# A change to a kernel

A Trainium2 kernel in raw Bass. Each change is traced through the code before it is run; then its result is given, and at the end why.

## The inputs

The reference program's inputs, by name, type and shape:

~~~text
L0_attn_x: float32 [4, 1024, 128]
L0_attn_w_qkv: float32 [384, 128]
L0_attn_b_qkv: float32 [384]
L0_attn_w_lepe: float32 [128, 1, 3]
L0_attn_b_lepe: float32 [128]
L0_ffn_g_shared: float32 [128]
L0_ffn_W1_s: float32 [2, 128, 512]
L0_ffn_b1_s: float32 [2, 512]
L0_ffn_W2_s: float32 [2, 512, 128]
L0_ffn_b2_s: float32 [2, 128]
L0_ffn_g_routed: float32 [128]
L0_ffn_W1_r: float32 [8, 128, 512]
L0_ffn_b1_r: float32 [8, 512]
L0_ffn_W2_r: float32 [8, 512, 128]
L0_ffn_b2_r: float32 [8, 128]
L0_ffn_centroids: float32 [128, 8]
~~~

## The kernel

This version passes the check below. Parts that the changes do not touch are left out, as marked.

~~~python
import concourse.bass as bass
from concourse import mybir
from contextlib import ExitStack
P = 128
C = 128
B, T = 4, 1024
NTOK = B * T
TILES = NTOK // P
BT = T // P
H, D = 16, 8
HG, J = 4, 4
GF = J * D
HID = 512
HT = HID // P
ES, ER = 2, 8
E = ES + ER
CH = 512
NCH = NTOK // CH
CT = CH // P
SCALE = float(D) ** -0.5
# ... lines 21 to 26 left out
AX = mybir.AxisListType
def wait_apart(eng, sem, value, passed):
    eng.wait_ge(sem, value)
    eng.sem_inc(passed, 1)
class Chain:
    def __init__(self, eng, sem, base=0, passed=None):
        self.eng, self.sem, self.base, self.n, self.passed = eng, sem, base, 0, passed
    def did(self, ins):
        ins.then_inc(self.sem, 1)
        self.n += 1
        return ins
    def settle(self, apart=False):
        self.eng.wait_ge(self.sem, self.base + self.n)
        if apart:
            self.eng.sem_inc(self.passed, 1)
def prologue(nc, keep, ffn, io, psum):
    QT = BT
    STEPS = 4
    with ExitStack() as ctx:
        def sb(name, shape, dt=F32):
            return ctx.enter_context(nc.sbuf_tensor(name, shape, dt))
        def sem(name):
            return ctx.enter_context(nc.semaphore(name))
# ... lines 50 to 82 left out
        passed = sem("p_passed")
# ... lines 84 to 90 left out
        own = sem("p_own")
# ... lines 92 to 101 left out
        xnT_out = sem("p_xnT_out")
        xrT_full = sem("p_xrT_full")
        xrT_out = sem("p_xrT_out")
# ... lines 105 to 114 left out
        def _(sp):
            x_v = io["x"].rearrange("b (t p) c -> b p t c", p=P)
            for i in range(2):
                sp.dma_start(x_q[i][:, :, :], x_v[i, :, :, :]).then_inc(x_in[i], 16)
                if i == 0:
                    sp.dma_start(ident[:, :], io["ident"]).then_inc(const_in, 16)
                    sp.dma_start(gains[:, :], io["gains"]).then_inc(const_in, 16)
                    sp.dma_start(cent[:, :], io["cent"]).then_inc(const_in, 16)
                    sp.dma_start(rank[:, :, :], io["rank"]).then_inc(const_in, 16)
            sp.dma_start(w1_in[0][:, :], io["w1"][:, 0, :]).then_inc(w1_ld[0], 16)
            sp.dma_start(w1_in[1][:, :], io["w1"][:, 1, :]).then_inc(w1_ld[1], 16)
            for i in range(2):
                sp.wait_ge(xn_ok, QT * (i + 1))
                sp.dma_start(x_q[i][:, :, :], x_v[2 + i, :, :, :]).then_inc(x_in[i], 16)
            with sp.Fori(1, E // 2) as pair:
                for i in range(2):
                    wait_apart(sp, w1_used, pair * 2 + i - 1, passed)
                    sp.dma_start(w1_in[i][:, :], io["w1"][:, bass.ds(pair * 2 + i, 1), :]
                                 .rearrange("p a n -> p (a n)")).then_inc(w1_ld[i], 16)
            sp.wait_ge(gateT_ok, 1)
            for h in range(2):
                sp.dma_start(io["gate_scratch"][h * P:(h + 1) * P, :], gateT[:, h, :]).then_inc(gateT_st, 16)
            sp.wait_ge(gateT_st, 32)
        @block.gpsimd
        def _(pool):
            for i in range(2):
                pool.dma_start(w2_in[i][:, :], io["w2"][:, i, :]).then_inc(w2_ld[i], 16)
            def split_pair(pair, more):
                for i in range(2):
# ... lines 144 to 146 left out
                    wait_apart(pool, w2_ld[i], 16 * (pair + 1), passed)
# ... lines 148 to 150 left out
                    if more:
                        wait_apart(pool, w2_used, e + 1, passed)
                        pool.dma_start(w2_in[i][:, :], io["w2"][:, bass.ds(e + 2, 1), :]
                                       .rearrange("p a n -> p (a n)")).then_inc(w2_ld[i], 16)
            with pool.Fori(0, E // 2 - 1) as pair:
                split_pair(pair, True)
# ... lines 157 to 162 stand in the diff
                    own_steps = Chain(dve, own, b * STEPS, passed)
                    dve.wait_ge(x_in[i], 16 * (pair + 1))
                    for t in range(QT):
                        last = nc.vector.bn_stats(st[:, t, :], x_q[i][:, t, :])
                    own_steps.did(last)
                    own_steps.settle(apart=True)
                    for t in range(QT):
                        last = nc.vector.bn_aggr(mv[:, t, :], st[:, t, :])
                    own_steps.did(last)
# ... lines 172 to 190 left out
                    for h in range(2):
# ... lines 192 to 195 left out
                        nc.vector.tensor_tensor(ffn["xrl"][:, cols], tr_r[h][:, :],
                                                ffn["xrh"][:, cols].bitcast(F32), ALU.subtract).then_inc(xrT_out, 1)
# ... lines 198 to 219 left out
            for k in range(2):
                src = score if k == 0 else left
                r.did(nc.vector.reduce_max(best[:, :], src[:, :, :], axis=AX.X))
                r.settle()
                r.did(nc.vector.tensor_tensor(hit[:, :, :], src[:, :, :], wide(best[:, :]), ALU.is_ge))
# ... lines 225 to 227 left out
                r.did(nc.vector.reduce_max(best[:, :], hit[:, :, :], axis=AX.X))
# ... lines 229 to 239 left out
            nc.vector.tensor_tensor(gate[:, :, :], gate[:, :, :], wide(rtotal[:, :]), ALU.mult).then_inc(gate_ok, 1)
            dve.wait_ge(gateT_full, 2)
# ... lines 242 to 247 stand in the diff
                    act.wait_ge(var_ok, b + 1)
                    nc.scalar.activation(sd[:, :], var_eps[:, :], ACT.Sqrt).then_inc(sd_ok, 1)
# ... lines 250 to 255 left out
                    for h in range(2):
                        act.wait_ge(xnT_full, 2 * b + h + 1 + 4)
                        nc.scalar.activation(xnT[:, bass.ds(b * T + h * CH, CH)], tr_n[h][:, :],
                                             ACT.Copy).then_inc(xnT_out, 1)
            act.wait_ge(logit_ok, 1)
            nc.scalar.activation(th[:, :, :], logit[:, 0:TILES * ER].rearrange("p (t e) -> p t e", e=ER),
                                 ACT.Tanh, scale=0.5).then_inc(th_ok, 1)
        @block.tensor
        def _(pe):
            pe.wait_ge(const_in, 64)
            pe.sem_inc(xnT_full, 4)
            with pe.Fori(0, B // 2) as pair:
                for i in range(2):
# ... lines 269 to 287 stand in the diff
            last.then_inc(logit_ok, 1)
            pe.wait_ge(gate_ok, 1)
# ... lines 290 to 293 left out
def experts(nc, keep, ffn, io, psum):
    NQ = E * HT
    NY = 1 + ER
    LAG = 3
    HB = 4
    TAIL_AT, CONV_AT = 10, 22
    with ExitStack() as ctx:
        def sb(name, shape, dt=F32):
            return ctx.enter_context(nc.sbuf_tensor(name, shape, dt))
        def sem(name):
            return ctx.enter_context(nc.semaphore(name))
# ... lines 305 to 326 left out
        passed = sem("f_passed")
# ... lines 328 to 337 left out
        pool_own = sem("f_pool_own")
        tail_ok = sem("f_tail_ok")
        aux_full = sem("f_aux_full")
# ... lines 341 to 343 left out
        rest_st = sem("f_rest_st")
# ... lines 345 to 347 left out
        conv_ok = sem("f_conv_ok")
# ... lines 349 to 359 left out
        def _(sp):
            for dst, src in ((b1, "b1"), (b2, "b2"), (wv, "wv"), (cols, "cols")):
                sp.dma_start(dst[:, :], io[src]).then_inc(const_in, 16)
            gate_v = io["gate_scratch"].rearrange("(c t e) n -> c e t n", t=CT, e=ER)
            x_v = io["x"].rearrange("b (h t p) c -> (b h) p t c", p=P, t=CT)
            rest_v = io["rest_scratch"].rearrange("(c t p) n -> c p t n", p=P, t=CT)
            def load_x(c):
                sp.dma_start(x_c[:, :, :], x_v[bass.ds(c, 1), :, :, :].rearrange("a p t c -> p (a t) c"))\
                  .then_inc(x_c_in, 16)
            def store_rest(c):
                wait_apart(sp, rest_ok, c + 1, passed)
                sp.dma_start(rest_v[bass.ds(c, 1), :, :, :].rearrange("a p t c -> p (a t) c"), rest[:, :, :])\
                  .then_inc(rest_st, 16)
            def body(c, par, tail):
                for y in range(1, NY):
                    wait_apart(sp, y_out, c * NY + (y if y <= 2 else y + 1), passed)
                    src = gate_v[bass.ds(c, 1), y - 1, :, :]
                    sp.dma_start(gates[gate_slot(y)][:, :].rearrange("p (t n) -> p t n", n=P),
                                 src.broadcast_to([P, CT, P])).then_inc(gates_in[gate_slot(y)], 16)
# ... lines 379 to 391 stand in the diff
                toks = bass.ds(c * CH, CH)
                m = slice(ht * P, (ht + 1) * P)
                bank = hid_ps[q % HB]
                pe.wait_ge(gelu_ok, c * NQ + q + 1)
                nc.tensor.matmul(bank[:, :], ffn["w1h"][:, e, m], ffn["xrh"][:, toks], start=True, stop=False)
                nc.tensor.matmul(bank[:, :], ffn["w1h"][:, e, m], ffn["xrl"][:, toks], start=False, stop=False)
                nc.tensor.matmul(bank[:, :], ffn["w1l"][:, e, m], ffn["xrh"][:, toks], start=False, stop=True)\
                  .then_inc(hid_full, 1)
            def down(c, par, q):
                e, ht = q // HT, q % HT
                y = max(0, e - ES + 1)
                first, last = q in (0, *range(ES * HT, NQ, HT)), ht == HT - 1 and e >= ES - 1
                bank = y_ps[(par + y) % 2]
                m = slice(ht * P, (ht + 1) * P)
# ... lines 406 to 412 left out
            def tail_transposes(c):
                pe.wait_ge(tail_ok, c + 1)
                pe.wait_ge(v_ok, 2 * (c // 2) + 2)
                for bank, src in ((aux[0], silu_g), (aux[1], lepe_g)):
                    for t in range(CT):
                        last = nc.tensor.transpose(bank[:, t * P:(t + 1) * P], src[:, t * P:(t + 1) * P], ident[:, :])
                    last.then_inc(aux_full, 1)
            def v_product(b, after):
                pe.wait_ge(silu_out, after)
                pe.wait_ge(rest_ok, after)
# ... lines 423 to 436 left out
            tail_transposes(NCH - 1)
        @block.scalar
        def _(act):
            act.sem_inc(gelu_ok, HB)
            act.wait_ge(const_in, 64)
            def tanh_part(c, par):
# ... lines 443 to 449 stand in the diff
                for q in range(NQ):
                    act.wait_ge(hid_full, c * NQ + q + 1)
# ... lines 452 to 456 left out
                    if q == TAIL_AT + 1 and tail:
                        silu_part(c - 1)
# ... lines 459 to 465 stand in the diff
            tanh_part(NCH - 1, 1)
            silu_part(NCH - 1)
        @block.vector
# ... lines 469 to 474 stand in the diff
            nc.vector.tensor_tensor(b2s[:, :], b2[:, 0:1], b2[:, 1:2], ALU.add).then_inc(ready, 1)
            dve.wait_ge(ready, 2)
# ... lines 477 to 483 left out
            def output(c, par, y):
                dve.wait_ge(down_ok, c * NQ + (ES + y) * HT + HB)
                bank = y_ps[(par + y) % 2]
                if y == 0:
                    nc.vector.scalar_tensor_tensor(acc[par][:, :], bank[:, :], b2s[:, 0:1],
                                                   xnT[:, bass.ds(c * CH, CH)], ALU.add, ALU.add)\
# ... lines 490 to 493 left out
                if y > 2 or not (type(c) is int and c == 0):
                    dve.wait_ge(acc_ok, c * ER + y - 2)
# ... lines 496 to 504 stand in the diff
                dve.wait_ge(v_ok, 2 * b + 2)
                dve.wait_ge(tail_ok, tails)
# ... lines 507 to 512 left out
                nc.vector.scalar_tensor_tensor(lepe[:, :], v_pad[:, 2:T + 2], cols[:, 2:3], lepe[:, :],
                                               ALU.mult, ALU.add).then_inc(conv_ok, 1)
# ... lines 515 to 526 left out
            rest_part(NCH - 1)
        @block.gpsimd
        def _(pool):
# ... lines 530 to 534 left out
            def tail_part(c, par):
                wait_apart(pool, tanh_ok, c + 1, passed)
# ... lines 537 to 547 stand in the diff
                if tail:
# ... lines 549 to 552 left out
            tail_part(NCH - 1, 1)
def attention(nc, keep, io, psum):
    N = B * HG
    KT = T // P
# ... lines 557 to 570 stand in the diff
        def sem(name):
            return ctx.enter_context(nc.semaphore(name))
# ... lines 573 to 576 left out
        cosine = sb("cosine", [P, KT, D // 2])
        sine = sb("sine", [P, KT, D // 2])
        pre = sb("pre", [P, KT, W])
        expd = sb("expd", [P, KT, 2 * GF])
        feat = sb("feat", [P, KT, 2 * J, D])
        rope = [sb(f"rope{i}", [P, KT, 2 * J, D // 2]) for i in range(4)]
        turned = sb("turned", [P, KT, 2 * J, D])
        stage = [sb(f"stage{i}", [P, KT, 2 * J, ROWS], F32R) for i in range(2)]
        v_raw = [sb(f"v_raw{i}", [P, KT, J, D]) for i in range(2)]
        v_st = [sb(f"v_st{i}", [P, KT, J, ROWS]) for i in range(2)]
        k_raw = [sb(f"k_raw{i}", [P, T], F32R) for i in range(2)]
        q_raw = [sb(f"q_raw{i}", [P, T], F32R) for i in range(2)]
# ... lines 589 to 603 stand in the diff
        passed = sem("a_passed")
# ... lines 605 to 610 left out
        pool_own = sem("a_pool_own")
        front_ok = sem("a_front_ok")
        raw_ok = sem("a_raw_ok")
        qmask_in = [sem(f"a_qmask_in{i}") for i in range(2)]
# ... lines 615 to 620 stand in the diff
        s_full = sem("a_s_full")
        exp_ok = sem("a_exp_ok")
        pv_ok = sem("a_pv_ok")
        pv_out = sem("a_pv_out")
        rsum_ok = sem("a_rsum_ok")
        attn_ok = sem("a_attn_ok")
        res_ok = sem("a_res_ok")
# ... lines 628 to 630 left out
        block = ctx.enter_context(nc.Block())
        def items(eng, body):
            for n in (-2, -1, 0):
                body(n, n % 2)
# ... lines 635 to 652 stand in the diff
            if f:
                out += [(AT_QKV[h], "qkv", h) for h in range(2)]
            if a:
                out += [(AT_SHIFT1, "shift", 1)]
            if a:
                out += [(SLOTS // 2 + 5, "out", 0)]
            if m:
# ... lines 660 to 667 stand in the diff
        @block.sync
        def _(sp):
            for dst, src in ((w_all, "wqkv"), (bias, "bqkv"), (cosine, "cosine"), (sine, "sine")):
                sp.dma_start(dst[:, :, :], io[src]).then_inc(const_in, 16)
            rest_v = io["rest_scratch"].rearrange("(b t p) (g f) -> p b g t f", p=P, t=KT, f=GF)
            out_v = io["out"].rearrange("b (h t p) (g f) -> p b g h t f", p=P, t=CT, f=GF)
            def body(n, par):
# ... lines 675 to 681 stand in the diff
                if m:
                    wait_apart(sp, raw_ok, 4 * (n + 2), passed)
                    if a:
                        sp.wait_ge(s_full, SLOTS * n)
# ... lines 686 to 705 stand in the diff
            items(sp, body)
            for h in range(2):
# ... lines 708 to 713 stand in the diff
            pool.wait_ge(const_in, 64)
            def front(f, par, base):
                own = Chain(pool, pool_own, base, passed)
                if not (type(f) is int and f < 2):
                    wait_apart(pool, pre_ok, 2 * (f - 1), passed)
                nc.gpsimd.tensor_copy(x_cur[par][:, :], xnT[:, bass.ds((f // HG) * T, T)]).then_inc(cur_ok, 1)
                nc.gpsimd.tensor_copy(w_cur[par][:, :], w_all[:, bass.ds(f % HG, 1), :]
                                      .rearrange("p a n -> p (a n)")).then_inc(cur_ok, 1)
                pool.wait_ge(exp_f_ok, f + 1)
                wait_apart(pool, pre_ok, 2 * (f + 1), passed)
                qk = pre[:, :, 0:2 * GF]
                flat = feat[:, :, :, :].rearrange("p t j d -> p t (j d)")
                own.did(nc.gpsimd.tensor_scalar(flat, qk, 0.0, None, ALU.max))
                own.did(nc.gpsimd.tensor_scalar(expd[:, :, :], expd[:, :, :], 1.0, None, ALU.min))
                nc.gpsimd.tensor_copy(v_raw[par][:, :, :, :].rearrange("p t j d -> p t (j d)"),
                                      pre[:, :, 2 * GF:W]).then_inc(front_ok, 1)
                own.settle()
                own.did(nc.gpsimd.tensor_tensor(flat, flat, expd[:, :, :], ALU.add))
                own.settle()
                cos_w = cosine[:, :, :].rearrange("p t (a d) -> p t a d", a=1).broadcast_to([P, KT, 2 * J, D // 2])
                sin_w = sine[:, :, :].rearrange("p t (a d) -> p t a d", a=1).broadcast_to([P, KT, 2 * J, D // 2])
                even, odd = feat[:, :, :, 0:D:2], feat[:, :, :, 1:D:2]
                for dst, src, table in ((0, even, cos_w), (1, odd, sin_w), (2, even, sin_w), (3, odd, cos_w)):
                    own.did(nc.gpsimd.tensor_tensor(rope[dst][:, :, :, :], src, table, ALU.mult))
                own.settle()
                own.did(nc.gpsimd.tensor_tensor(turned[:, :, :, 0:D:2], rope[0][:, :, :, :], rope[1][:, :, :, :],
                                                ALU.subtract))
                own.did(nc.gpsimd.tensor_tensor(turned[:, :, :, 1:D:2], rope[2][:, :, :, :], rope[3][:, :, :, :],
                                                ALU.add))
                own.settle(apart=True)
                if not (type(f) is int and f < 2):
                    wait_apart(pool, q_sh_ok, 2 * (f - 1), passed)
                st = stage[par]
                own.did(nc.gpsimd.tensor_copy(st[:, :, :, HI0:D].rearrange("p t j d -> p (t j) d"),
                                              turned[:, :, :, :].rearrange("p t j d -> p (t j) d")))
                own.did(nc.gpsimd.tensor_copy(st[:, :, 0:J, THIRD:THIRD + D], turned[:, :, 0:J, :]))
                own.did(nc.gpsimd.tensor_copy(st[:, :, J:2 * J, SECOND:SECOND + D], turned[:, :, J:2 * J, :]))
                own.settle()
                nc.gpsimd.tensor_tensor(st[:, :, 0:J, SECOND:SECOND + D], turned[:, :, 0:J, :],
                                        st[:, :, 0:J, HI0:D].bitcast(F32), ALU.subtract).then_inc(front_ok, 1)
                nc.gpsimd.tensor_tensor(st[:, :, J:2 * J, THIRD:THIRD + D], turned[:, :, J:2 * J, :],
                                        st[:, :, J:2 * J, HI0:D].bitcast(F32), ALU.subtract).then_inc(front_ok, 1)
# ... lines 756 to 764 stand in the diff
                own.did(nc.gpsimd.tensor_tensor(stage[par][:, ts, 0:J, SHIFT + 1:SHIFT + 2], src,
                                                hi.bitcast(F32), ALU.subtract))
                own.settle()
                pool.sem_inc(shift_ok, 1)
                assert own.n == POOL_MAX
            def values(m, par):
                if not (type(m) is int and m < 2):
                    pool.wait_ge(pv_ok, GROUPS * (m - 1) + 2)
                wait_apart(pool, front_ok, 3 * m + 1, passed)
                nc.gpsimd.tensor_copy(v_st[par][:, :, :, 0:D].rearrange("p t j d -> p (t j) d"),
                                      v_raw[par][:, :, :, :].rearrange("p t j d -> p (t j) d")).then_inc(v_st_ok, 1)
            def combine(n, par, h, base):
                own = Chain(pool, pool_own, base, passed)
                pool.wait_ge(attn_ok, 2 * n + h + 1)
                pool.wait_ge(rest_in[par], 16 * (n // 2 + 1))
                if not (type(n) is int and n == 0):
                    pool.wait_ge(res_st[h], 16 * n)
                a_v = attn[h][:, :, :, :].rearrange("p t j d -> p t (j d)")
                gate = silu_t[:, bass.ds((n // HG) * KT + h * CT, CT), bass.ds((n % HG) * GF, GF)]
                own.did(nc.gpsimd.tensor_tensor(result[h][:, :, :], a_v, gate, ALU.mult))
# ... lines 785 to 798 stand in the diff
                if f:
                    front(n + 2, par, base)
                    base = base + POOL_FRONT
                if m:
                    values(n + 1, 1 - par)
                if a:
                    combine(n, par, 0, base)
                    base = base + POOL_OUT
# ... lines 807 to 814 stand in the diff
            pe.wait_ge(ready, 5)
            pe.sem_inc(pv_ok, 2)
            def score(n, par, s):
                qh, kt, j = s // (KT * J), s // J % KT, s % J
                if s == 0:
                    pe.wait_ge(kmask_in[par], 16 * J * (n // 2 + 1))
# ... lines 821 to 827 stand in the diff
                if g == 0:
# ... lines 829 to 850 stand in the diff
                        pe.wait_ge(cur_ok, 2 * (n + 3))
                    if kind in "kq":
                        pe.wait_ge(front_ok, 3 * (n + 3))
# ... lines 854 to 860 stand in the diff
                        if kind == "qkv":
                            last = nc.tensor.matmul(bank[:, t * W:(t + 1) * W], x_cur[par][:, tile * P:(tile + 1) * P],
                                                    w_cur[par][:, :], start=True, stop=True)
                            continue
                        if kind == "out":
                            src = pv_sb[:, t * P:(t + 1) * P]
                        else:
                            st = stage[par if kind != "shift" or part == 1 else 1 - par]
                            heads = slice(J, 2 * J) if kind == "k" else slice(0, J)
                            src = st[:, tile, heads, :].rearrange("p j r -> p (j r)").bitcast(F32)
                        last = nc.tensor.transpose(bank[:, t * P:(t + 1) * P], src, ident[:, :])
# ... lines 872 to 897 stand in the diff
                    if kind == "qkv" and part == 1:
                        act.wait_ge(pre_ok, 2 * (n + 3))
                        nc.scalar.activation(expd[:, :, :], pre[:, :, 0:2 * GF], ACT.Exp).then_inc(exp_f_ok, 1)
                    if kind in ("k", "q", "shift"):
                        act.wait_ge(round_full, r + 1)
# ... lines 903 to 909 stand in the diff
                        nc.scalar.activation(dst[:, part * CH:(part + 1) * CH], bank[:, :], ACT.Copy)\
                          .then_inc(q_sh_ok if kind == "shift" else raw_ok, 1)
                        done = (2 * (n + (part == 0)) + part + 1) if kind == "shift" \
                            else 4 * (n + 2) + 2 * (kind == "q") + part + 1
                        act.wait_ge(q_sh_ok if kind == "shift" else raw_ok, done)
# ... lines 915 to 928 stand in the diff
                nc.vector.memset(stage[i][:, :, :, SHIFT:ROWS].bitcast(F32), 0.0).then_inc(ready, 1)
            nc.vector.memset(q_mask[0][:, :, :].bitcast(F32), 0.0)
            for i in range(2):
                nc.vector.memset(k_mask[i][:, :, :].bitcast(F32), 0.0)
            dve.wait_ge(ready, 3)
            for i in range(2):
# ... lines 935 to 945 stand in the diff
                        dve.wait_ge(round_full, r + 1)
                        f = n + 2
                        if part == 0 and not (type(n) is int and n < -1):
                            dve.wait_ge(front_ok, 3 * f)
                        wide = bias[:, bass.ds(f % HG, 1), :].broadcast_to([P, CT, W])
                        nc.vector.tensor_tensor(pre[:, part * CT:(part + 1) * CT, :],
                                                bank[:, 0:CT * W].rearrange("p (t w) -> p t w", w=W),
                                                wide, ALU.add).then_inc(pre_ok, 1)
                        dve.wait_ge(pre_ok, 2 * f + part + 1)
                        dve.sem_inc(round_free, 1)
                    if kind == "out":
# ... lines 957 to 980 stand in the diff
    with ExitStack() as ctx:
        keep = {
            "ident": ctx.enter_context(nc.sbuf_tensor("ident", [P, P], F32)),
            "xnT": ctx.enter_context(nc.sbuf_tensor("xnT", [P, NTOK], F32)),
            "silu_t": ctx.enter_context(nc.sbuf_tensor("silu_t", [P, TILES, C], F32)),
# ... lines 986 to 988 left out
        with ExitStack() as c2:
            psum = [c2.enter_context(nc.psum_tensor(f"ps{i}", [P, 512], F32)) for i in range(8)]
            ffn = {k: c2.enter_context(nc.sbuf_tensor(k, [P, NTOK], F32R)) for k in ("xrh", "xrl")}
            ffn |= {k: c2.enter_context(nc.sbuf_tensor(k, [P, E, HID], F32R)) for k in ("w1h", "w1l", "w2h", "w2l")}
# ... lines 993 to 1001 stand in the diff
    import concourse.bacc as bacc
# ... lines 1003 to 1042 left out
~~~

## The check

Each version is built for the chip and then run in the instruction-level simulator with its race detector on. The run must end, and the outputs must be finite and agree with the reference within bounds. A version can fail by a data race, a semaphore race, a deadlock, NaN or inf, wrong values, a read of memory that it has not written, or a refusal by the build. The simulator fills memory that was never written with NaN and refuses most reads of bytes that still belong to an earlier tile.

## Change 1, to the kernel above

~~~diff
--- before.py
+++ after.py
@@ -157,6 +157,7 @@
             split_pair(E // 2 - 1, False)
         @block.vector
         def _(dve):
+            dve.sem_inc(xrT_out, 2)
             with dve.Fori(0, B // 2) as pair:
                 for i in range(2):
                     b = pair * 2 + i
@@ -242,6 +243,7 @@
             nc.vector.tensor_copy(gateT[:, :, :].rearrange("p h n -> p (h n)"), tr_g[:, 0:2 * P]).then_inc(gateT_ok, 1)
         @block.scalar
         def _(act):
+            act.sem_inc(xnT_out, 2)
             with act.Fori(0, B // 2) as pair:
                 for i in range(2):
                     b = pair * 2 + i
@@ -269,19 +271,19 @@
                     b = pair * 2 + i
                     for h in range(2):
                         pe.wait_ge(xn_ok, QT * b + 4 * (h + 1))
-                        pe.wait_ge(xnT_out, 2 * b)
+                        pe.wait_ge(xnT_out, 2 * b + 2)
                         for k in range(4):
                             last = nc.tensor.transpose(tr_n[h][:, k * P:(k + 1) * P], xn_q[i][:, 4 * h + k, :],
                                                        ident[:, :])
                         last.then_inc(xnT_full, 1)
                     for h in range(2):
                         pe.wait_ge(xr_ok, QT * b + 4 * (h + 1))
-                        pe.wait_ge(xrT_out, 2 * b)
+                        pe.wait_ge(xrT_out, 2 * b + 2)
                         for k in range(4):
                             last = nc.tensor.transpose(tr_r[h][:, k * P:(k + 1) * P], xr_q[i][:, 4 * h + k, :],
                                                        ident[:, :])
                         last.then_inc(xrT_full, 1)
-            pe.wait_ge(xnT_out, 2 * B)
+            pe.wait_ge(xnT_out, 2 * B + 2)
             for t in range(TILES):
                 last = nc.tensor.matmul(logit[:, t * ER:(t + 1) * ER], xnT[:, t * P:(t + 1) * P], cent[:, :],
                                         start=True, stop=True)
@@ -379,13 +381,15 @@
                     if y == 4 and tail:
                         store_rest(c - 1)
                         load_x(c)
+            sp.sem_inc(rest_st, 16)
             load_x(0)
             chunks(sp, body)
             store_rest(NCH - 1)
-            sp.wait_ge(rest_st, 16 * NCH)
+            sp.wait_ge(rest_st, 16 * (NCH + 1))
         @block.tensor
         def _(pe):
             pe.sem_inc(down_ok, HB)
+            pe.sem_inc(aux_full, 2)
             pe.wait_ge(const_in, 64)
             def up(c, q):
                 e, ht = q // HT, q % HT
@@ -443,7 +447,7 @@
                 act.wait_ge(acc_ok, (c + 1) * ER)
                 nc.scalar.activation(tanh_g[:, :], acc[par][:, :], ACT.Tanh, scale=0.5).then_inc(tanh_ok, 1)
             def silu_part(c):
-                act.wait_ge(aux_full, 2 * c + 1)
+                act.wait_ge(aux_full, 2 * c + 1 + 2)
                 nc.scalar.activation(silu_t[:, bass.ds(c * CT, CT), :],
                                      aux[0][:, :].rearrange("p (t n) -> p t n", n=P), ACT.Copy).then_inc(silu_out, 1)
             def body(c, par, tail):
@@ -459,7 +463,7 @@
                     if q == CONV_AT + 1 and par == 0:
                         for h in range(2):
                             act.wait_ge(v_full, c + h + 1)
-                            act.wait_ge(conv_ok, c // 2)
+                            act.wait_ge(conv_ok, c // 2 + 1)
                             nc.scalar.activation(v_pad[:, 1 + h * CH:1 + (h + 1) * CH], aux[h][:, :],
                                                  ACT.Identity, bias=cols[:, 4:5]).then_inc(v_ok, 1)
             chunks(act, body)
@@ -469,6 +473,7 @@
         def _(dve):
             dve.sem_inc(split_ok, 2)
             dve.sem_inc(y_out, 2)
+            dve.sem_inc(conv_ok, 1)
             nc.vector.memset(v_pad[:, 0:1], 0.0)
             nc.vector.memset(v_pad[:, T + 1:T + 2], 0.0).then_inc(ready, 1)
             dve.wait_ge(const_in, 64)
@@ -496,9 +501,9 @@
                 nc.vector.scalar_tensor_tensor(gated[slot][:, :], bank[:, :], b2[:, ES + y - 1:ES + y],
                                                gates[slot][:, :], ALU.add, ALU.mult).then_inc(y_out, 1)
             def rest_part(c):
-                dve.wait_ge(aux_full, 2 * c + 2)
+                dve.wait_ge(aux_full, 2 * c + 2 + 2)
                 dve.wait_ge(x_c_in, 16 * (c + 1))
-                dve.wait_ge(rest_st, 16 * c)
+                dve.wait_ge(rest_st, 16 * (c + 1))
                 nc.vector.tensor_tensor(rest[:, :, :], aux[1][:, :].rearrange("p (t n) -> p t n", n=P),
                                         x_c[:, :, :], ALU.add).then_inc(rest_ok, 1)
             def convolve(b, tails):
@@ -537,11 +542,10 @@
                 own = Chain(pool, pool_own, 2 * c)
                 own.did(nc.gpsimd.tensor_scalar(tanh_g[:, :], tanh_g[:, :], 0.5, 0.5, ALU.mult, ALU.add))
                 own.settle()
-                if not (type(c) is int and c == 0):
-                    pool.wait_ge(aux_full, 2 * c)
+                pool.wait_ge(aux_full, 2 * c + 2)
                 own.did(nc.gpsimd.tensor_tensor(silu_g[:, :], acc[par][:, :], tanh_g[:, :], ALU.mult))
                 own.settle()
-                pool.wait_ge(conv_ok, c // 2 + 1)
+                pool.wait_ge(conv_ok, c // 2 + 2)
                 nc.gpsimd.tensor_tensor(lepe_g[:, :], lepe[:, par * CH:(par + 1) * CH], silu_g[:, :],
                                         ALU.mult).then_inc(tail_ok, 1)
             def body(c, par, tail):
@@ -557,14 +561,15 @@
     QH = T // CH
     SLOTS = QH * KT * J
     GROUPS = QH * KT
-    PAIRS = KT * J
+    HALVES = 2 * KT * J
+    SB, MB = 4, 2
     W = 3 * GF
     ROWS = 32
     HI0, SECOND, THIRD, SHIFT = 0, D, 2 * D, 3 * D
     FRONT_ROUNDS, ROUNDS = 6, 10
     POOL_FRONT, POOL_MAX, POOL_OUT = 12, 2, 1
     POOL_STEPS = POOL_FRONT + QH * POOL_MAX + QH * POOL_OUT
-    AT_SHIFT1, AT_QKV, AT_K, AT_Q, AT_SHIFT0 = 12, (2, 5), (44, 47), (50, 53), 40
+    AT_SHIFT1, AT_QKV, AT_K, AT_Q, AT_SHIFT0, AT_LAST_OUT = 14, (3, 9), (44, 47), (50, 53), 40, 6
     with ExitStack() as ctx:
         def sb(name, shape, dt=F32):
             return ctx.enter_context(nc.sbuf_tensor(name, shape, dt))
@@ -589,15 +594,16 @@
         k_mask = [sb(f"k_mask{i}", [P, J, T], F32R) for i in range(2)]
         q_mask = [sb(f"q_mask{i}", [P, J, T], F32R) for i in range(2)]
         q_sh = [sb(f"q_sh{i}", [P, T], F32R) for i in range(2)]
-        neg_max = [sb(f"neg_max{i}", [P, KT, J, 1]) for i in range(2)]
+        neg_half = [sb(f"neg_half{i}", [P, KT, J, 2]) for i in range(2)]
+        neg_max = sb("neg_max", [P, KT, J, 1])
         prob = [sb(f"prob{i}", [P, J, CH]) for i in range(2)]
         pv_sb = sb("pv_sb", [P, CH])
         r_sum = sb("r_sum", [P, CT, J, 1])
         attn = [sb(f"attn{i}", [P, CT, J, D]) for i in range(2)]
         rest = [sb(f"rest_a{i}", [P, KT, GF]) for i in range(2)]
         result = [sb(f"result{i}", [P, CT, GF]) for i in range(2)]
-        s_ps = [psum[0], psum[1]]
-        m_ps = [psum["m0"], psum["m1"]]
+        s_ps = psum[0:SB]
+        m_ps = psum[SB:SB + MB]
         pv_ps = psum[6]
         bank = psum[7]
         const_in = sem("a_const_in")
@@ -615,6 +621,7 @@
         kmask_in = [sem(f"a_kmask_in{i}") for i in range(2)]
         max_full = sem("a_max_full")
         max_ok = sem("a_max_ok")
+        neg_ok = sem("a_neg_ok")
         shift_ok = sem("a_shift_ok")
         q_sh_ok = sem("a_q_sh_ok")
         v_st_ok = sem("a_v_st_ok")
@@ -635,18 +642,20 @@
             with eng.Fori(0, (N - 4) // 2) as pair:
                 body(pair * 2 + 1, 1)
                 body(pair * 2 + 2, 0)
-            for n in range(N - 3, N):
+            for n in range(N - 3, N + 1):
                 body(n, n % 2)
         def has(n):
             if type(n) is not int:
                 return True, True, True
-            return n >= 0, 0 <= n + 1 < N, n + 2 < N
+            return 0 <= n < N, 0 <= n + 1 < N, n + 2 < N
+        def after(n):
+            return type(n) is not int or 1 <= n <= N
         def rounds_before(n):
-            if type(n) is not int or 0 <= n <= N - 2:
-                return 2 * FRONT_ROUNDS + 1 + ROUNDS * n
-            if n < 0:
-                return FRONT_ROUNDS * (n + 2)
-            return rounds_before(N - 2) + ROUNDS - FRONT_ROUNDS
+            if type(n) is int and n < 1:
+                return sum(len(schedule(i)) for i in range(-2, n))
+            if type(n) is not int or n <= N - 2:
+                return rounds_before(0) + ROUNDS * n - 1
+            return rounds_before(n - 1) + len(schedule(n - 1))
         def schedule(n):
             a, m, f = has(n)
             out = []
@@ -660,8 +669,8 @@
                 out += [(AT_SHIFT0, "shift", 0)]
             if f:
                 out += [(AT_K[h], "k", h) for h in range(2)] + [(AT_Q[h], "q", h) for h in range(2)]
-            if a:
-                out += [(SLOTS, "out", 1)]
+            if after(n):
+                out += [(AT_LAST_OUT, "out", 1)]
             return [(*r, i) for i, r in enumerate(sorted(out, key=lambda r: r[0]))]
         def at(n, slot):
             return [(kind, part, rounds_before(n) + i) for s, kind, part, i in schedule(n) if s == slot]
@@ -675,7 +684,7 @@
                 a, m, f = has(n)
                 if a:
                     if not (type(n) is int and n < 2):
-                        wait_apart(sp, res_ok, 2 * (n - 1), passed)
+                        wait_apart(sp, res_ok, 2 * (n - 1) + 2, passed)
                     src = rest_v[:, bass.ds(n // HG, 1), bass.ds(n % HG, 1), :, :]
                     sp.dma_start(rest[par][:, :, :], src.rearrange("p b g t f -> p (b g t) f"))\
                       .then_inc(rest_in[par], 16)
@@ -686,20 +695,20 @@
                     for j in range(J):
                         sp.dma_start(k_mask[1 - par][j * ROWS:(j + 1) * ROWS, j, :].bitcast(F32),
                                      k_raw[1 - par][j * ROWS:(j + 1) * ROWS, :].bitcast(F32)).then_inc(kmask_in[1 - par], 16)
+                if after(n):
+                    store(n - 1, 1)
                 if a:
                     store(n, 0)
                 if f:
                     wait_apart(sp, raw_ok, 4 * (n + 3), passed)
                     if a:
-                        sp.wait_ge(max_full, PAIRS * (n + 1))
+                        sp.wait_ge(max_full, HALVES * (n + 1))
                     for j in range(J):
                         rows = slice(j * ROWS, j * ROWS + SHIFT)
                         sp.dma_start(q_mask[par][rows, j, :].bitcast(F32),
                                      q_raw[par][rows, :].bitcast(F32)).then_inc(qmask_in[par], 16)
-                if a:
-                    store(n, 1)
             def store(n, h):
-                wait_apart(sp, res_ok, 2 * n + h + 1, passed)
+                wait_apart(sp, res_ok, 2 * n + h + 1 + 2, passed)
                 dst = out_v[:, bass.ds(n // HG, 1), bass.ds(n % HG, 1), h, :, :]
                 sp.dma_start(dst.rearrange("p b g t f -> p (b g t) f"), result[h][:, :, :]).then_inc(res_st[h], 16)
             sp.wait_ge(ready, 5)
@@ -708,6 +717,7 @@
                 sp.wait_ge(res_st[h], 16 * N)
         @block.gpsimd
         def _(pool):
+            pool.sem_inc(res_ok, 2)
             for i in range(2):
                 nc.gpsimd.memset(v_st[i][:, :, :, D:ROWS], 0.0)
             nc.gpsimd.memset(q_mask[1][:, :, :].bitcast(F32), 0.0).then_inc(ready, 1)
@@ -756,9 +766,9 @@
                 assert own.n == POOL_FRONT
             def shift(m, par, h, base):
                 own = Chain(pool, pool_own, base, passed)
-                wait_apart(pool, max_ok, PAIRS * m + (h + 1) * PAIRS // 2 + 2, passed)
+                wait_apart(pool, neg_ok, 2 * m + h + 1, passed)
                 ts = slice(h * CT, (h + 1) * CT)
-                src = neg_max[par][:, ts, :, :]
+                src = neg_max[:, ts, :, :]
                 hi = stage[par][:, ts, 0:J, SHIFT:SHIFT + 1]
                 own.did(nc.gpsimd.tensor_copy(hi, src))
                 own.settle()
@@ -785,14 +795,21 @@
                 own.settle()
                 nc.gpsimd.tensor_tensor(result[h][:, :, :], result[h][:, :, :],
                                         rest[par][:, h * CT:(h + 1) * CT, :], ALU.add).then_inc(res_ok, 1)
+            def steps_of(n):
+                a, m, f = has(n)
+                return POOL_OUT * (after(n) + a) + POOL_MAX * (a + m) + POOL_FRONT * f
+            def steps_before(n):
+                if type(n) is int and n < 1:
+                    return sum(steps_of(i) for i in range(-2, n))
+                if type(n) is not int or n <= N - 2:
+                    return steps_before(0) + POOL_STEPS * n - POOL_OUT
+                return steps_before(n - 1) + steps_of(n - 1)
             def body(n, par):
                 a, m, f = has(n)
-                if type(n) is not int or 0 <= n <= N - 2:
-                    base = 2 * POOL_FRONT + POOL_MAX + POOL_STEPS * n
-                elif n < 0:
-                    base = POOL_FRONT * (n + 2)
-                else:
-                    base = 2 * POOL_FRONT + POOL_MAX + POOL_STEPS * (N - 2) + POOL_STEPS - POOL_FRONT
+                base = steps_before(n)
+                if after(n):
+                    combine(n - 1, 1 - par, 1, base)
+                    base = base + POOL_OUT
                 if a:
                     shift(n, par, 1, base)
                     base = base + POOL_MAX
@@ -807,8 +824,6 @@
                 if m:
                     shift(n + 1, 1 - par, 0, base)
                     base = base + POOL_MAX
-                if a:
-                    combine(n, par, 1, base)
             items(pool, body)
         @block.tensor
         def _(pe):
@@ -821,7 +836,7 @@
                 if s in (0, SLOTS // 2):
                     pe.wait_ge(q_sh_ok, 2 * n + qh + 1)
                 pe.wait_ge(exp_ok, SLOTS * n + s + 1)
-                nc.tensor.matmul(s_ps[s % 2][:, :], k_mask[par][:, j, kt * P:(kt + 1) * P],
+                nc.tensor.matmul(s_ps[s % SB][:, :], k_mask[par][:, j, kt * P:(kt + 1) * P],
                                  q_sh[par][:, qh * CH:(qh + 1) * CH], start=True, stop=True).then_inc(s_full, 1)
             def weigh(n, par, g):
                 kt = g % KT
@@ -829,22 +844,19 @@
                     pe.wait_ge(v_st_ok, n + 1)
                 if kt == 0:
                     pe.wait_ge(pv_out, QH * n + g // KT + 1)
-                pe.wait_ge(exp_ok, SLOTS * n + J * (g + 1) + 2)
+                pe.wait_ge(exp_ok, SLOTS * n + J * (g + 1) + SB)
                 for j in range(J):
                     last = nc.tensor.matmul(pv_ps[j * ROWS:(j + 1) * ROWS, :], v_st[par][:, kt, j, :],
                                             prob[g % 2][:, j, :], start=kt == 0, stop=kt == KT - 1)
                 last.then_inc(pv_ok, 1)
             def maxima(m, par, k):
-                qt, j = k // J, k % J
+                qt, j, kh = k // 2 // J, k // 2 % J, k % 2
                 if k == 0:
                     pe.wait_ge(qmask_in[par], 16 * J * (m // 2 + 1))
                     pe.wait_ge(raw_ok, 4 * (m + 1))
-                pe.wait_ge(max_ok, PAIRS * m + k + 1)
-                for kh in range(2):
-                    last = nc.tensor.matmul(m_ps[k % 2][:, kh * CH:(kh + 1) * CH],
-                                            q_mask[par][:, j, qt * P:(qt + 1) * P],
-                                            k_raw[par][:, kh * CH:(kh + 1) * CH], start=True, stop=True)
-                last.then_inc(max_full, 1)
+                pe.wait_ge(max_ok, HALVES * (m + 1) + k + 1)
+                nc.tensor.matmul(m_ps[k % MB][:, :], q_mask[par][:, j, qt * P:(qt + 1) * P],
+                                 k_raw[par][:, kh * CH:(kh + 1) * CH], start=True, stop=True).then_inc(max_full, 1)
             def rounds(n, par, slot):
                 for kind, part, r in at(n, slot):
                     if kind == "qkv":
@@ -854,7 +866,7 @@
                     if kind == "shift":
                         pe.wait_ge(shift_ok, 2 * (n + (part == 0)) + part + 1)
                     if kind == "out":
-                        pe.wait_ge(pv_out, QH * n + part + 1 + 1)
+                        pe.wait_ge(pv_out, QH * (n - part) + part + 1 + 1)
                     pe.wait_ge(round_free, r + 1)
                     for t in range(CT):
                         tile = part * CT + t
@@ -872,26 +884,26 @@
                     last.then_inc(round_full, 1)
             def body(n, par):
                 a, m, f = has(n)
-                for s in range(SLOTS + 1):
-                    if a and s < SLOTS:
+                for s in range(SLOTS):
+                    if a:
                         score(n, par, s)
-                    if m and s % 2 == 1:
-                        maxima(n + 1, 1 - par, s // 2)
+                    if m:
+                        maxima(n + 1, 1 - par, s)
                     if a and s % J == 1 and s > J:
                         weigh(n, par, s // J - 1)
-                    if a and s == SLOTS:
-                        weigh(n, par, GROUPS - 1)
+                    if s == 1 and after(n):
+                        weigh(n - 1, 1 - par, GROUPS - 1)
                     rounds(n, par, s)
             items(pe, body)
         @block.scalar
         def _(act):
-            act.sem_inc(exp_ok, 2)
+            act.sem_inc(exp_ok, SB)
             def soften(n, par, s):
                 qh, kt, j = s // (KT * J), s // J % KT, s % J
                 if j == 0:
                     act.wait_ge(pv_ok, GROUPS * n + s // J + 1)
                 act.wait_ge(s_full, SLOTS * n + s + 1)
-                nc.scalar.activation(prob[s // J % 2][:, j, :], s_ps[s % 2][:, :], ACT.Exp, scale=SCALE)\
+                nc.scalar.activation(prob[s // J % 2][:, j, :], s_ps[s % SB][:, :], ACT.Exp, scale=SCALE)\
                   .then_inc(exp_ok, 1)
             def rounds(n, par, slot):
                 for kind, part, r in at(n, slot):
@@ -903,7 +915,7 @@
                         other = kind == "shift" and part == 0
                         dst = {"k": k_raw, "q": q_raw, "shift": q_sh}[kind][1 - par if other else par]
                         if kind == "k" and has(n)[0]:
-                            act.wait_ge(max_full, PAIRS * (n + 1))
+                            act.wait_ge(max_full, HALVES * (n + 1))
                             act.wait_ge(kmask_in[par], 16 * J * (n // 2 + 1))
                         if kind == "q" and has(n)[0]:
                             act.wait_ge(qmask_in[par], 16 * J * (n // 2 + 1))
@@ -915,14 +927,14 @@
                         act.sem_inc(round_free, 1)
             def body(n, par):
                 a, m, f = has(n)
-                for s in range(SLOTS + 1):
-                    if a and s < SLOTS:
+                for s in range(SLOTS):
+                    if a:
                         soften(n, par, s)
                     rounds(n, par, s)
             items(act, body)
         @block.vector
         def _(dve):
-            dve.sem_inc(max_ok, 2)
+            dve.sem_inc(max_ok, HALVES + MB)
             dve.sem_inc(round_free, 1)
             dve.sem_inc(pv_out, 1)
             for i in range(2):
@@ -935,11 +947,19 @@
                 nc.vector.memset(stage[i][:, :, J:2 * J, SHIFT:SHIFT + 2].bitcast(F32), 1.0)
                 nc.vector.memset(v_st[i][:, :, :, D:D + 1], 1.0).then_inc(ready, 1)
             def largest(m, par, k):
-                qt, j = k // J, k % J
-                dve.wait_ge(max_full, PAIRS * m + k + 1)
-                nc.vector.tensor_reduce(out=neg_max[par][:, qt, j, :], in_=m_ps[k % 2][:, :], axis=AX.X, op=ALU.max,
-                                        negate=True)\
+                qt, j, kh = k // 2 // J, k // 2 % J, k % 2
+                dve.wait_ge(max_full, HALVES * m + k + 1)
+                nc.vector.tensor_reduce(out=neg_half[par][:, qt, j, kh:kh + 1], in_=m_ps[k % MB][:, :], axis=AX.X,
+                                        op=ALU.max, negate=True)\
                    .then_inc(max_ok, 1)
+                if (k + 1) % (HALVES // 2) == 0:
+                    h = k // (HALVES // 2)
+                    ts = slice(h * CT, (h + 1) * CT)
+                    dve.wait_ge(max_ok, HALVES * (m + 1) + k + 1 + MB)
+                    if not (type(m) is int and m == 0):
+                        dve.wait_ge(shift_ok, 2 * (m - 1) + h + 1)
+                    nc.vector.tensor_tensor(neg_max[:, ts, :, :], neg_half[par][:, ts, :, 0:1],
+                                            neg_half[par][:, ts, :, 1:2], ALU.min).then_inc(neg_ok, 1)
             def rounds(n, par, slot):
                 for kind, part, r in at(n, slot):
                     if kind == "qkv":
@@ -957,24 +977,26 @@
                         dve.wait_ge(round_full, r + 1)
                         v = bank[:, :].rearrange("p (t j r) -> p t j r", t=CT, r=ROWS)
                         nc.vector.reciprocal(r_sum[:, :, :, :], v[:, :, :, D:D + 1]).then_inc(rsum_ok, 1)
-                        dve.wait_ge(rsum_ok, 2 * n + part + 1)
-                        if not (type(n) is int and n == 0):
-                            dve.wait_ge(res_ok, 2 * n)
+                        item = n - part
+                        dve.wait_ge(rsum_ok, 2 * item + part + 1)
+                        dve.wait_ge(res_ok, 2 * (item - 1) + part + 1 + 2)
                         nc.vector.tensor_tensor(attn[part][:, :, :, :], v[:, :, :, 0:D],
                                                 r_sum[:, :, :, :].broadcast_to([P, CT, J, D]),
                                                 ALU.mult).then_inc(attn_ok, 1)
-                        dve.wait_ge(attn_ok, 2 * n + part + 1)
+                        dve.wait_ge(attn_ok, 2 * item + part + 1)
                         dve.sem_inc(round_free, 1)
             def take_values(n, h):
                 dve.wait_ge(pv_ok, GROUPS * n + (h + 1) * KT + 2)
                 nc.vector.tensor_copy(pv_sb[:, :], pv_ps[:, :]).then_inc(pv_out, 1)
             def body(n, par):
                 a, m, f = has(n)
-                for s in range(SLOTS + 1):
-                    if m and s % 2 == 1:
-                        largest(n + 1, 1 - par, s // 2)
-                    if a and s in (SLOTS // 2 + 2, SLOTS):
-                        take_values(n, s // SLOTS)
+                for s in range(SLOTS):
+                    if m:
+                        largest(n + 1, 1 - par, s)
+                    if a and s == SLOTS // 2 + 2:
+                        take_values(n, 0)
+                    if s == 2 and after(n):
+                        take_values(n - 1, 1)
                     rounds(n, par, s)
             items(dve, body)
 def build(nc, io):
@@ -993,9 +1015,7 @@
             prologue(nc, keep, ffn, io, psum)
             experts(nc, keep, ffn, io, psum)
         with ExitStack() as c3:
-            def bank(name, n=1):
-                return c3.enter_context(nc.psum_tensor(name, [P, 512 * n], F32))
-            psum = {0: bank("s0"), 1: bank("s1"), "m0": bank("m0", 2), "m1": bank("m1", 2), 6: bank("pv"), 7: bank("sh")}
+            psum = [c3.enter_context(nc.psum_tensor(f"pa{i}", [P, 512], F32)) for i in range(8)]
             attention(nc, keep, io, psum)
 def kernel(**inputs):
     import numpy as np
~~~

### Trace

1. Hunks in order.
- Prologue: `xrT_out` and `xnT_out` start at 2, and PE waits rise by 2.
- Experts: `rest_st` starts at 16, `aux_full` at 2 and `conv_ok` at 1; waits shift to match, and `tail_part` loses its `c == 0` guard.
- Attention constants: `PAIRS` becomes `HALVES` = 64, `SB` = 4, `MB` = 2. Slots move: qkv (3, 9), shift1 14, last out 6.
- Buffers: `neg_half` (two), a single `neg_max`, and new semaphore `neg_ok`. PSUM: `s_ps` banks 0-3, `m_ps` banks 4-5, pv 6, rounds 7.
- `items` runs to n = 16. `after(n)`, `rounds_before`, `schedule`: round "out 1" of item n-1 moves to slot 6 of body n.
- SP: store(n-1, 1) moves into body n, and `res_ok` waits rise by 2. Pool: `res_ok` starts at 2, `shift` waits on `neg_ok`, step counting is new, and `combine(n - 1, 1 - par, 1, base)` stands at the head of the body.
- PE: one half per maxima, and weigh 15 moves to slot 1 of the next body. ACT: bank s % 4. DVE: `largest` with a merge, and `take_values(n - 1, 1)` at slot 2.
- Build: eight one-bank PSUM tensors.

2. Prologue counts. Bank `tr_n[h]` at b=0 waits `xnT_out` ≥ 2, which the initial 2 gives. At b=1 it waits ≥ 4, met by 2 plus two copies. The final wait is 2B+2 = 10, from 2 + 8. `xrT_out` follows the same sums. These agree.

3. Experts counts. silu_part(0) waits `aux_full` ≥ 3, that is 2 plus the first transpose group; rest_part(0) waits 4. tail_part(0) waits 2, satisfied at once; tail_part(1) waits 4, both earlier groups. For `conv_ok`, ACT waits c//2+1 (1 at c=0, initial) and Pool waits c//2+2 (2 at c=0, one convolution). `rest_st`: rest_part(c) waits 16(c+1), the initial 16 plus c stores, and the end waits 144 for 8 stores. The Trainium skill (DMA: Bandwidth & Descriptors) says a DMA semaphore must be 0 at first DMA use, and `sp.sem_inc(rest_st, 16)` breaks that advice. Whether this check enforces it is not shown, so it stays a possible fault only. Lines 423 to 436 and 507 to 512 are unseen.

4. Round numbering. schedule(-2) has 6 rounds, schedule(-1) has 7, schedule(0) has 9 (no last out), and bodies 1 to 13 have 10. rounds_before(0) = 13; rounds_before(1) = 13+10-1 = 22 = 13+9. Body 14 starts at 152 and holds shift1, out0, shift0 and out1, so body 15 starts at 156. It holds 3, and body 16 starts at 159 with 1. Contiguous.

5. Pool step counting. Body -2 has 12, body -1 has 2+12 = 14, and body 0 has 1 + 4 + 12 = 17. steps_before(0) = 26 and steps_before(1) = 43 = 26 + 18 - 1, with `POOL_STEPS` = 12+4+2 = 18. The bases agree.

6. Score and maxima rings. score(n,s) waits 64n+s+1 with the initial 4, so slot s-4 has been read. maxima(m,k) waits 64(m+1)+k+1 with initial 66, so k-2 has been reduced. After largest(m,k), `max_ok` is 66+64m+k+1, exactly the self-wait before the merge. Reuse of `neg_max` half h waits `shift_ok` ≥ 2(m-1)+h+1, which is the end of Pool's shift(m-1, h). Negated halves merged by min give the negated maximum. No race appears here.

7. pv path. PE slot 1 of body n runs weigh(n-1,15), waiting `exp_ok` ≥ 64(n-1)+64+4 = 64n+4, all softens of item n-1. DVE slot 2 waits `pv_ok` ≥ 16(n-1)+16+2, which that weigh supplies. weigh(n,0) at PE slot 5 waits `pv_out` ≥ 2n+1, from that copy. `pv_sb` is rewritten at DVE slot 2, after DVE passed out0's `round_full`. `v_st[1-par]` is rewritten only after `pv_ok` ≥ 16n+2. Ordered.

8. Does the moved combine block anything PE needs before slot 6? Take n = 1, the first body of the loop. Pool's order is combine(0, 0, 1, base), then shift(1, 1, 1), then front(3, ...). combine begins with `pool.wait_ge(attn_ok, 2 * n + h + 1)`, with item 0 and h = 1: `attn_ok` ≥ 2. The printed increments of `attn_ok` are the `.then_inc(attn_ok, 1)` in DVE's out rounds. Out0 of item 0, at slot 37 of body 0, gives 1. The second is out1 of item 0, now at `AT_LAST_OUT` = 6 of body 1.

9. DVE's slot 6 round waits `round_full` for its transposes. PE must reach slot 6 of body 1, after slot 3. At slot 3 the round is ("qkv", 0), where PE executes `pe.wait_ge(cur_ok, 2 * (n + 3))`, here ≥ 8. `cur_ok` rises by two per front. front(0), front(1) and front(2), in Pool bodies -2, -1 and 0, give 6. The missing two are the `x_cur` and `w_cur` copies at the start of front(3), which Pool issues after combine(0, ..., 1).

10. Could an initial increment break the ring? The printed preambles raise `res_ok` on Pool, `pv_ok` on PE, `exp_ok` on ACT, and `max_ok`, `round_free`, `pv_out` on DVE. Neither `attn_ok` nor `cur_ok` is among them. Could front(3) have run earlier? Body 0 calls `front(n + 2, ...)` = front(2) only. Could another engine pass slot 3 for PE? DVE at slot 3 waits `round_full` of the qkv round, which PE has not issued. The cycle is Pool (`attn_ok` 2) → DVE slot 6 → PE slot 6 → PE slot 3 (`cur_ok` 8) → Pool front(3). In the old order combine(n, par, 1) ended Pool's body n and its out round was at slot 64 of that same body, so no later front stood between them.

11. SP is not needed for the cycle: the rest load of body 1 waits `res_ok` ≥ 2, given at the start, and combine's `res_st[1]` wait is 0 for item 0. The stop therefore depends on no timing.

12. Weighing: the counters, bank rings and numbering hold, and the `rest_st` preset is only a possible objection. The ring at body n = 1 is met on every schedule, before any output of item 1. The forecast is a hang in attention: Pool on `attn_ok`, PE on `cur_ok`, with the other engines following.

Verdict before the run: it deadlocks (chance of passing: 4 in 100).

### Result

The version deadlocked.

~~~text
DeadlockException: Deadlock detected!
simulate(): machine quiescent with 6 timeline(s) still parked — deadlock:
  Core 0: PL waits for DVE, DVE waits for PE, PE waits for PL.
  The program has branches, so an instruction said to be still to come may never run.
  Core 0: PL is stuck at I-11647 (FusedRegOps): a_attn_ok (Sem182) is 1 and must be >= 2. DVE I-10579 (TensorTensor, kernel.py:983) would add 1, but comes 15 instructions after I-11703, where DVE is stuck; 10 more instructions would add to it.
  Core 0: DVE is stuck at I-11703 (FusedRegOps, just before kernel.py:971): a_round_full (Sem160) is 22 and must be >= 23. PE I-6330 (Matmult, kernel.py:874) would add 1, but comes 4 instructions after I-11677, where PE is stuck; 37 more instructions would add to it.
  Core 0: PE is stuck at I-11677 (FusedRegOps, just before kernel.py:874): a_cur_ok (Sem159) is 6 and must be >= 8. PL I-5248 (TensorCopy, kernel.py:729) would add 1, but comes 17 instructions after I-11647, where PL is stuck; 5 more instructions would add to it.
  Core 0: SP is stuck at I-4911 (EventSemaphore, just before kernel.py:713): a_res_ok (Sem183) is 3 and must be >= 4. PL I-5226 (TensorTensor, kernel.py:796) would add 1, but comes 6 instructions after I-11647, where PL is stuck; 10 more instructions would add to it.
  Core 0: ACT is stuck at I-8958 (Activation, kernel.py:906): a_s_full (Sem177) is 68 and must be >= 69. PE I-6263 (Matmult, kernel.py:839) adds 1 on each pass of its loop, and PE is stuck in that loop at I-11677; 319 more instructions would add to it.
~~~

## Trying a fix

Steps 8 to 10 found it: Pool waits in `combine` for `attn_ok` 2 (is 1), DVE for `round_full` 23 (is 22), PE for `cur_ok` 8 (is 6). The repair must issue front's copies before that combine; moving `combine` behind `front` keeps slot 6.

~~~diff
--- before.py
+++ after.py
@@ -808,7 +808,4 @@
                 a, m, f = has(n)
                 base = steps_before(n)
-                if after(n):
-                    combine(n - 1, 1 - par, 1, base)
-                    base = base + POOL_OUT
                 if a:
                     shift(n, par, 1, base)
@@ -817,4 +814,7 @@
                     front(n + 2, par, base)
                     base = base + POOL_FRONT
+                if after(n):
+                    combine(n - 1, 1 - par, 1, base)
+                    base = base + POOL_OUT
                 if m:
                     values(n + 1, 1 - par)
~~~

Front needs `exp_f_ok` from slot 9 and `q_sh_ok` from slot 14; DVE's slot 6 needs only `res_ok` 2n, from the previous Pool body. PE, ACT and DVE do not need the moved combine before slot 37, where Pool's next combine follows it anyway. Step totals and the order of `res_ok` are unchanged. The main risk is a fault the stop hid: a semaphore race on `res_ok`, or an error in the last bodies up to n = 16. Chance of passing: 80 in 100.

The patched version passed the check.

The pass confirms that issuing `front` before the combine of item n-1 cures the ring; the patched version was not run on a chip. The slot stays 6, but that combine now also waits for all of `front`, more than the two copies. The cause's "must issue front's copies before that combine" is too strong: by the code, `AT_LAST_OUT` = 2, ahead of qkv at 3, would also cut the ring, though that was not run.

## Why change 1 failed

The deciding rule comes from the code and the message: each engine passes its waits in program order, and here the only further increments lie behind blocked waits. Before the change, combine of half 1 closed Pool's body, behind the copies. A chip would hang as well, since the Trainium skill (Debugging Trainium Hangs) names an unsatisfiable set of semaphore waits as a cause. That was not run.

The trace in hindsight. Steps 8 to 10 decided it and hold. Step 4's count of rounds before body 1 agrees with the message. Step 11 holds too: SP is stuck only at the store of item 0's second half, which lies outside the ring.

Step 3's doubt over `sp.sem_inc(rest_st, 16)` is settled for the checker only: the simulation reached attention without objecting, and the patched version passes with that line in place. The chip side stays open. Step 3 did not read the left-out lines; the message confirms step 10's counts.

To carry over. When work of item n-1 is moved to the head of the next pass on one engine, list the increments that engine now issues behind the new wait. Check that no other engine needs them before the round that satisfies that wait.
